# Linear self-attention, cross-attention and a top-two routed expert feed-forward layer

A Trainium2 kernel in raw Bass, and a series of changes to it. Each change is traced through the code, then its result is given.

The kernel runs one layer in three phases over batch pairs of 128 rows: linear self-attention, cross-attention over 1500 context positions, and a router with expert tiles. Each engine has its own instruction stream: SP loads and stores, Pool makes constants and gathers and scatters expert rows, PE multiplies and transposes into the banks of `PS`, and ACT and DVE move and transform the results. Large buffers such as `mid`, `turned`, `wide` and `arena` are reused under several views in later phases. All order between engines comes from counted semaphores, and `link` orders dependent DVE steps through `chain`. The router turns each chosen slot into one-hot rows `which` and values `what`, and PE multiplies them into the table from which the gather and scatter indices are made.

## The inputs

The reference program's inputs, by name, type and shape:

~~~text
x: float32 [32, 56, 128]
ctx_1024: float32 [32, 1500, 128]
L0_attn_Wq: float32 [128, 128]
L0_attn_Wk: float32 [128, 128]
L0_attn_Wv: float32 [128, 128]
L0_attn_Wo: float32 [128, 128]
L0_attn_bo: float32 [128]
L0_attn_proj: float32 [16, 32, 8]
L0_xattn_w_sim: float32 [384]
L0_xattn_b_sim: float32 [1]
L0_xattn_W_qv: float32 [512, 128]
L0_xattn_b_qv: float32 [128]
L0_ffn_Wr1: float32 [128, 64]
L0_ffn_br1: float32 [64]
L0_ffn_ln_scale: float32 [64]
L0_ffn_ln_bias: float32 [64]
L0_ffn_Wr2: float32 [64, 8]
L0_ffn_br2: float32 [8]
L0_ffn_W1: float32 [8, 128, 1024]
L0_ffn_b1: float32 [8, 1024]
L0_ffn_W2: float32 [8, 512, 128]
L0_ffn_b2: float32 [8, 128]
~~~

## The kernel

This version passes the check below. Parts that the changes do not touch are left out, as marked.

~~~python
from contextlib import ExitStack
import concourse.bass as bass
from concourse import mybir
F32 = mybir.dt.float32
BF16 = mybir.dt.bfloat16
I32 = mybir.dt.int32
U32 = mybir.dt.uint32
ALU = mybir.AluOpType
ACT = mybir.ActivationFunctionType
AX = mybir.AxisListType
P = 128
HALF = 64
def tiles(eng, count, ring, body, head=4):
    turns = (count - head - ring) // ring
    for t in range(head):
        body(t, t % ring)
    if turns > 0:
        with eng.Fori(head, head + ring * (turns - 1) + 1, ring) as t0:
            for k in range(ring):
                body(t0 + k, (head + k) % ring)
    for t in range(head + ring * max(turns, 0), count):
        body(t, t % ring)
def before(t, n):
    return isinstance(t, int) and t < n
def after(t, n, count):
    return isinstance(t, int) and t + n >= count
def build(nc, a, out):
    B, T, D = a["x"].shape
    J = a["ctx_1024"].shape[1]
    H, DK, M = 16, 8, 32
    HM = H * M
    PAIRS = B // 2
    CH = 12
    JP = J // CH
    CG = 4
    NG = CH // CG
    W = CG * JP
    QT = 4
    QW = QT * P
    CR = 4
    E = a["L0_ffn_W1"].shape[0]
    R1 = D // 2
    F = a["L0_ffn_W2"].shape[1]
    FT = F // P
    NT = PAIRS * P
    FULL = B * T // P
    NC = 2 * PAIRS // 4
    KT = 2 * B * T // P + E - 1
    assert (D, T, J, JP * CH) == (P, 56, 1500, J) and JP <= P and B * T % P == 0
    accd = [nc.dram_tensor(f"accumulated{i}", (NT, D), F32, kind="Internal").ap() for i in range(2)]
    x2d = nc.dram_tensor("x2_rows", (NT, D + E), F32, kind="Internal").ap()
    with ExitStack() as ctx:
        def sb(name, shape, dt=F32):
            return ctx.enter_context(nc.sbuf_tensor(name, shape, dt))
        def sem(name):
            return ctx.enter_context(nc.semaphore(name))
        PS = ctx.enter_context(nc.psum_tensor("PS", [P, 8, 512], F32))
# ... lines 58 to 102 left out
        rden = sb("rden", [P, 2, H])
        mg = sb("mg", [P, 2, P])
        mgT = sb("mgT", [P, 2, P])
        xb = sb("xb", [P, 4, P])
        wide = sb("wide", [P, 2, PAIRS, P])
        res, hqT = wide[:, 0], wide[:, 1]
        st = sb("st", [P, PAIRS, 6])
        mv = sb("mv", [P, PAIRS, 2])
        rstd = sb("rstd", [P, PAIRS])
        shift = sb("shift", [P, PAIRS])
        xn = sb("xn", [P, 2, P])
        rows = phi[:, :, :].rearrange("p k f -> p (k f)").rearrange("p (t i) -> p t i", i=P)
        tmpr = sb("tmpr", [P, P])
        arena = sb("arena", [P, CR * 2 * CH * P])
        cx = arena[:, :].rearrange("p (r b c d) -> p r b c d", r=CR, b=2, c=CH)
        turned = sb("turned", [P, 2 * 2 * J])
        cxT = turned[:, :].rearrange("p (u b j) -> p u b j", u=2, b=2)
        mid = sb("mid", [P, J + NG * 4 * P])
        ex = mid[:, 0:J]
        etT = mid[:, J:].rearrange("p (g c i) -> p g c i", g=NG, c=CG)
        xnT = sb("xnT", [P, PAIRS, P])
        xw = sb("xw", [P, 2, P])
        rs = sb("rs", [P, 2, 1])
        m3 = sb("m3", [P, NG])
        nm = sb("nm", [P, 2, 1])
# ... lines 128 to 138 left out
        x3 = res
        x4 = turned[:, 3 * PAIRS * R1:3 * PAIRS * R1 + NT].rearrange("p (t i) -> p t i", t=PAIRS)
        zT = mid[:, J:J + 2 * QW].rearrange("p (k i) -> p k i", k=2)
        x2 = xnT
        x2s = mid[:, 0:2 * QW].rearrange("p (k i) -> p k i", k=2)
        rt0, rt1, rt2 = (turned[:, i * PAIRS * R1:(i + 1) * PAIRS * R1].rearrange("p (t n) -> p t n", t=PAIRS)
                         for i in range(3))
        rstat = sb("rstat", [P, 3, PAIRS])
        hrT = mid[:, J:J + PAIRS // 2 * P].rearrange("p (q n) -> p q n", q=PAIRS // 2)
        lg = sb("lg", [P, PAIRS, E])
        top = sb("top", [P, PAIRS, 8])
# ... lines 150 to 157 left out
        tiles_e = sb("tiles_e", [P, E])
        base = sb("base", [P, 2, E])
        parts_e = sb("parts_e", [P, E, E])
        last_tile = sb("last_tile", [P, E])
        full = mid[:, KT * E:KT * E + E * FULL].rearrange("p (e n) -> p e n", e=E)
        slot = sb("slot", [P, PAIRS, E])
        sel = sb("sel", [P, 2, PAIRS, E])
        slu = sb("slu", [P, 3, 2 * PAIRS], U32)
        late_tile = mid[:, 0:KT * E].rearrange("p (k e) -> p k e", k=KT)
        ekf = sb("ekf", [P, KT])
        eki = sb("eki", [P, KT], I32)
        which = wide[:, 0].rearrange("p t i -> p (t i)").bitcast(BF16).rearrange("p (n i) -> p n i", i=P)
        what = turned[:, 0:2 * PAIRS * KT].bitcast(BF16).rearrange("p (n c k) -> p n c k", n=2 * PAIRS, c=2)
        hits = mid[:, KT * E + E * FULL:KT * (E + 2 * PAIRS) + E * FULL].rearrange("p (n k) -> p n k", k=KT)
        hi1 = sb("hi1", [P, 2 * PAIRS])
        minus_lo = sb("minus_lo", [P, NC])
        apart = mid[:, J + 512:J + 512 + NC * P].rearrange("p (n i) -> p n i", i=P)
        gates = sb("gates", [P, 2, PAIRS, E])
        w2s = arena[:, 0:E * FT * D].rearrange("p (e f d) -> p e f d", e=E, f=FT)
        w1t = arena[:, E * FT * D:E * FT * D + 4 * F].rearrange("p (u f) -> p u f", u=2)
        gidx = sb("gidx", [P, KT], U32)
        sidx = sb("sidx", [P, KT], U32)
        tmpk = sb("tmpk", [P, KT])
        tokk = sb("tokk", [P, KT])
        gs = sb("gs", [P, 2, 1], U32)
        ss = sb("ss", [P, 2, 1], U32)
        spare = sb("spare", [P, 1])
        xg = sb("xg", [P, 2, D + E])
        gk = sb("gk", [P, KT * E])
        xgT = sb("xgT", [P, 2, P])
        g2, gg = (turned[:, i * 2 * F:(i + 1) * 2 * F].rearrange("p (u f) -> p u f", u=2) for i in range(2))
        yb = sb("yb", [P, 2, P])
        ys = sb("ys", [P, 2, P])
        first_loaded = sem("first_loaded")
        consts_loaded = sem("consts_loaded")
        late_loaded = sem("late_loaded")
# ... lines 194 to 201 left out
        (a_qkv, a_feat, a_kv, a_phT, a_num, a_mT, a_wo, a_sq, a_exp, a_v, a_phTs, a_mTs, a_max, a_nrm, a_c, a_sub,
         a_kvm, a_dn, a_rc, a_mg, a_res, a_st, a_phi, a_xb) = (sem("a_" + n) for n in (
             "qkv feat kv phT num mT wo sq exp v phTs mTs max nrm c sub kvm dn rc mg res st phi xb").split())
        (b_T, b_evA, b_evD, b_S, b_mx, b_nm, b_exp, b_ET, b_etD, b_etA, b_pv, b_hq, b_HT, b_hqT, b_xn, b_rows, b_XT, b_xnT,
         b_xw, b_rs, b_rm, b_sum, b_rz) = (sem("b_" + n) for n in (
             "T evA evD S mx nm exp ET etD etA pv hq HT hqT xn rows XT xnT xw rs rm sum rz").split())
        h_tr, h_cp, h_sub, h_ex, h_w, h_wT, h_wcol, h_head, h_hcb, h_x3, h_x4 = (
            sem("h_" + n) for n in "tr cp sub ex w wT wcol head hcb x3 x4".split())
        c_mm, c_z, c_T = (sem("c_" + n) for n in "mm z T".split())
        d_xn, d_T, d_cp, d_h, d_rows, d_zero = (sem("d_" + n) for n in "xn T cp h rows zero".split())
        (r_hc, r_sq, r_vs, r_sd, r_nrm, r_sc, r_ln, r_lnD, r_ge, r_T, r_Tc, r_lg, r_dif, r_exp, r_chosen, r_first, r_gate, r_rank,
         r_hits, r_lo, r_apart, r_whichA, r_what, r_which, r_table, r_index, r_experts) = (sem("r_" + n) for n in (
# ... lines 214 to 224 left out
        def over_tiles(v):
            return v[:, :].unsqueeze(1).broadcast_to([P, QT, R1])
# ... lines 227 to 240 left out
        def experts(eng, first, count=1):
            return nc.values_load_multi_w_load_instructions(
                eki[0:1, bass.ds(first, count)], engines=[eng.engine], min_val=0, max_val=E - 1,
                skip_runtime_bounds_check_because="they are counted from 0 up and cut off at E - 1 when computed")[1]
        FIRST = [(projT[:, :], a["projT"]), (wqk[:, 0, :], a["L0_attn_Wq"]), (wqk[:, 1, :], a["L0_attn_Wk"])]
        CONSTS = [
# ... lines 247 to 249 left out
        LATE = [
            (wsim[:, :], a["wsimT"]), (w1_b[:, :], a["L0_xattn_w_sim"][0:D].partition_broadcast(P)),
            (bsim[:, :], a["L0_xattn_b_sim"].partition_broadcast(PAIRS)),
            (wqv[:, :, :], a["L0_xattn_W_qv"].rearrange("(k p) n -> p k n", p=P)),
            (bqv[:, :], a["L0_xattn_b_qv"].rearrange("(p a) -> p a", a=1)),
            (wr1[:, :], a["L0_ffn_Wr1"]),
            (wr2[0:R1, 0, :], a["L0_ffn_Wr2"]), (wr2[R1:P, 1, :], a["L0_ffn_Wr2"]),
            (br1_b[:, :], a["L0_ffn_br1"].partition_broadcast(P)),
            (lns_b[:, :], a["L0_ffn_ln_scale"].partition_broadcast(P)),
            (lnb_b[:, :], a["L0_ffn_ln_bias"].partition_broadcast(P)),
            (br2_b[:, :], a["L0_ffn_br2"].partition_broadcast(P)),
            (b2b[:, :, :], a["L0_ffn_b2"].partition_broadcast(P)), (b1c[:, :], a["b1T"]),
        ]
        ATTENTION_CONSTS = 12
        POOL_CONSTS = 23
        @block.sync
        def _(sp):
            for dst, src in FIRST:
                sp.dma_start(dst, src).then_inc(first_loaded, 16)
            for dst, src in CONSTS:
                sp.dma_start(dst, src).then_inc(consts_loaded, 16)
            def load_x(t, k):
                if not before(t, 2):
                    sp.wait_ge(a_feat, t - 1)
                    sp.wait_ge(a_xb, t - 1)
                sp.dma_start(xT[:, k, :].rearrange("p (b i) -> p b i", b=2)[:, :, 0:T],
                             a["xT"][:, t, :, :]).then_inc(xT_loaded[k], 16)
# ... lines 277 to 287 left out
            for p in range(CR):
                load_x(2 * p, 0)
                load_x(2 * p + 1, 1)
                load_ctx(p, p)
            sp.wait_ge(pool_consts, POOL_CONSTS)
            for dst, src in LATE:
                sp.dma_start(dst, src).then_inc(late_loaded, 16)
# ... lines 295 to 320 left out
                sp.wait_ge(o_y, q + 1)
                sp.wait_ge(o_yD, q + 1)
                for b in range(2):
                    sp.dma_start(out.rearrange("(t b) i d -> b i t d", b=2)[b][:, part],
                                 wide[b * HALF:b * HALF + T, 0, part]).then_inc(o_done, 16)
            sp.wait_ge(o_done, 32 * (PAIRS // QT))
        @block.gpsimd
        def _(pool):
            pool.memset(xT[:, :, :], 0.0).then_inc(pool_consts, 1)
            pool.memset(xn_in[:, :, :], 0.0).then_inc(pool_consts, 1)
            pool.memset(ident[:, :], 0.0).then_inc(pool_consts, 1)
            pool.memset(headmask[:, :], 1.0).then_inc(pool_consts, 1)
            pool.memset(kvmask[:, :, :, :, :].rearrange("p a b h c -> p (a b) h c"), 1.0).then_inc(pool_consts, 1)
            pool.memset(vv[:, :, :, :, :, :], 0.0).then_inc(pool_consts, 1)
            pool.memset(eps6[:, :], 1e-6).then_inc(pool_consts, 1)
            pool.wait_ge(pool_consts, 7)
            pool.affine_select(out=headmask[:, :], in_=headmask[:, :], compare_op=ALU.is_ge, fill=0.0, base=0,
                               pattern=[[-DK, H]], channel_multiplier=1).then_inc(pool_consts, 1)
            pool.affine_select(out=ident[:, :], in_=ident[:, :], compare_op=ALU.not_equal, fill=1.0, base=0,
                               pattern=[[-1, P]], channel_multiplier=1).then_inc(pool_consts, 1)
            pool.affine_select(out=kvmask[:, :, :, :, :].rearrange("p a b h c -> p (a b) h c"), in_=kvmask[:, :, :, :, :].rearrange("p a b h c -> p (a b) h c"), compare_op=ALU.is_ge, fill=0.0, base=0,
                               pattern=[[0, 8], [-M, 4], [0, DK + 1]], channel_multiplier=1).then_inc(pool_consts, 1)
            pool.wait_ge(pool_consts, 10)
            pool.affine_select(out=headmask[:, :], in_=headmask[:, :], compare_op=ALU.is_ge, fill=0.0, base=DK - 1,
                               pattern=[[DK, H]], channel_multiplier=-1).then_inc(pool_consts, 1)
            pool.affine_select(out=kvmask[:, :, :, :, :].rearrange("p a b h c -> p (a b) h c"), in_=kvmask[:, :, :, :, :].rearrange("p a b h c -> p (a b) h c"), compare_op=ALU.is_ge, fill=0.0,
                               base=M - 1, pattern=[[0, 8], [M, 4], [0, DK + 1]],
                               channel_multiplier=-1).then_inc(pool_consts, 1)
            pool.memset(wr2[:, :, :], 0.0).then_inc(pool_consts, 1)
            pool.memset(eps5[:, :], 1e-5).then_inc(pool_consts, 1)
            pool.memset(one[:, :], 1.0).then_inc(pool_consts, 1)
            pool.memset(ba[:, :, :], 0.0).then_inc(pool_consts, 1)
            pool.memset(ones_bf[:, :], 1.0).then_inc(pool_consts, 1)
            pool.memset(below[:, :], 1.0).then_inc(pool_consts, 1)
            pool.memset(zero[:, :], 0.0).then_inc(pool_consts, 1)
            pool.iota(iota[:, :], [[1, P]], base=0, channel_multiplier=0,
                      allow_small_or_imprecise_dtypes=True).then_inc(pool_consts, 1)
            pool.iota(iota1[:, :], [[1, KT]], base=1, channel_multiplier=0,
                      allow_small_or_imprecise_dtypes=True).then_inc(pool_consts, 1)
            pool.iota(line1[:, :], [[0, 1]], base=1, channel_multiplier=1,
                      allow_small_or_imprecise_dtypes=True).then_inc(pool_consts, 1)
            pool.wait_ge(pool_consts, 22)
            pool.affine_select(out=below[:, :], in_=below[:, :], compare_op=ALU.is_ge, fill=0.0, base=-1,
                               pattern=[[1, P]], channel_multiplier=-1).then_inc(pool_consts, 1)
            pool.wait_ge(consts_loaded, 16 * len(CONSTS))
            def attention(t, k):
                x = k % 2
                pool.wait_ge(x_loaded[x], 16 * (t - x) + 32)
                if not before(t, 4):
                    pool.wait_ge(a_res, t - 3)
                pool.tensor_tensor(xb[:, k], xn_in[:, x], bo_b[:, :], ALU.add).then_inc(a_xb, 1)
                if not before(t, 1):
                    key_epsilon(t - 1, 1 - x)
            def key_epsilon(t, x):
                pool.wait_ge(a_exp, t + 1)
                pool.tensor_tensor(phi[:, x, HM:2 * HM], phi[:, x, HM:2 * HM], eps6[:, :].broadcast_to([P, HM]),
                                   ALU.add).then_inc(a_phi, 1)
            tiles(pool, PAIRS, 4, attention)
            key_epsilon(PAIRS - 1, 1)
            def products(p):
                pool.wait_ge(b_hqT, p + 1)
                pool.tensor_tensor(x3[:, p], xnT[:, p], hqT[:, p], ALU.mult).then_inc(h_x3, 1)
            def cross(p, k):
                pool.wait_ge(b_xn, p + 1)
                pool.tensor_copy(rows[:, p], xn[:, k % 2]).then_inc(b_rows, 1)
                pool.wait_ge(b_nm, p + 1)
                pool.wait_ge(b_rs, p + 1)
# ... lines 388 to 421 left out
            def copy_gather_index(k, u):
                if not before(k, 2):
                    pool.wait_ge(gathered[u], 8 * (k - u))
                pool.tensor_copy(gs[:, u], gidx[:, bass.ds(k, 1)]).then_inc(f_gs, 1)
            def copy_scatter_index(k, u):
                if before(k, 1):
                    pool.wait_ge(r_index, 2)
                if not before(k, 2):
                    pool.wait_ge(added[u], 8 * (k - u))
                pool.tensor_copy(ss[:, u], sidx[:, bass.ds(k, 1)]).then_inc(f_ss, 1)
            LAG = 5
            def gather(k, u):
# ... lines 434 to 448 left out
            def expert_tile(k, u, last=False):
                gather(k, u)
                if before(k, LAG):
                    copy_gather_index(k + 1, 1 - u)
                else:
                    scatter(k - LAG, (u - LAG) % 2, last)
            pool.wait_ge(r_index, 1)
            pool.wait_ge(d_rows, 32)
            pool.wait_ge(d_gates, 16)
# ... lines 458 to 469 left out
        def _(act):
            for i in range(2):
                act.wait_ge(composite, i + 1)
                act.activation(wfeat[:, i], psF[:, i * HM:(i + 1) * HM], ACT.Copy,
                               scale=float(DK) ** -0.5).then_inc(composite_sb, 1)
            act.wait_ge(pool_consts, ATTENTION_CONSTS)
            def features(t, k):
                act.wait_ge(a_sub, 2 * t + 2)
                act.activation(phi[:, k], phi[:, k], ACT.Exp).then_inc(a_exp, 1)
            def phT_copy(t, k):
                act.wait_ge(a_phT, t + 1)
                if not before(t, 2):
                    act.wait_ge(a_num, t - 1)
                act.activation(phT[:, k], psT, ACT.Identity, bias=eps6[:, :]).then_inc(a_phTs, 1)
            def mT_copy(t, k):
                act.wait_ge(a_mT, t + 1)
                if not before(t, 2):
                    act.wait_ge(a_wo, t - 1)
                act.activation(mgT[:, k], psW[:, 0:P], ACT.Copy).then_inc(a_mTs, 1)
            def attention(t, k):
# ... lines 490 to 492 left out
                if not before(t, 2):
                    act.wait_ge(a_nrm, t - 1)
                act.activation(sq[:, k], psQ[:, 0:2 * P], ACT.Square, scale=float(2 * DK) ** -0.5).then_inc(a_sq, 1)
                if not before(t, 2):
                    act.wait_ge(a_kv, t - 1)
# ... lines 498 to 509 left out
            def ready_table(function):
                act.activation(spare[:, :], eps6[:, :], function)
            def deviations(n, first, end):
                act.wait_ge(ln_ag, n)
                act.activation(rstd[:, first:end], mv[:, first:end, 1], ACT.Sqrt, bias=eps5[:, :]).then_inc(ln_sd, 1)
            def turned_x(p):
                act.wait_ge(b_XT, p + 1)
                act.activation(xnT[:, p], psO, ACT.Copy).then_inc(b_xnT, 1)
            def turned_ctx(p, u, g):
                act.wait_ge(b_T, 6 * p + g + 1)
                if g == 0 and not before(p, 2):
                    act.wait_ge(b_S, NG * (p - 1))
                act.activation(cxT[:, u, g // 3, g % 3 * W:(g % 3 + 1) * W], psC[:, 0], ACT.Copy).then_inc(b_evA, 1)
            def hq_turned(p):
                act.wait_ge(b_HT, p + 1)
                act.activation(hqT[:, p], psO, ACT.Copy).then_inc(b_hqT, 1)
# ... lines 526 to 534 left out
            def cross(p, k):
# ... lines 536 to 556 left out
                if not before(p, 1):
                    act.wait_ge(b_HT, p)
                act.activation(hq[:, :], psO, ACT.Copy, scale=rz[:, u]).then_inc(b_hq, 1)
            mT_copy(PAIRS - 2, 0)
            act.wait_ge(pool_consts, POOL_CONSTS)
            turned_ctx(0, 0, 0)
            turned_ctx(0, 0, 2)
# ... lines 564 to 584 left out
            def deviations_z(q):
                part = slice(q * QT, (q + 1) * QT)
                act.wait_ge(ln_ag, q + 2)
                act.activation(rstd[:, part], mv[:, part, 1], ACT.Sqrt, bias=eps5[:, :]).then_inc(ln_sd, 1)
            def x2_rows(q):
                act.wait_ge(ln_sh, q + 1)
                for t in range(q * QT, (q + 1) * QT):
                    last = act.activation(x2[:, t], PS[:, 4 + q, t % QT * P:(t % QT + 1) * P], ACT.Identity,
                                          bias=shift[:, t:t + 1], scale=rstd[:, t:t + 1])
                last.then_inc(d_xn, 1)
            def x2_turned(q):
                act.wait_ge(d_T, q + 1)
                if q >= 2:
                    act.wait_ge(d_h, q - 1)
                act.activation(x2s[:, q % 2], PS[:, q, :], ACT.Copy).then_inc(d_cp, 1)
            def squares(q):
                part = slice(q * QT, (q + 1) * QT)
                act.wait_ge(r_hc, q + 1)
                act.activation(rt1[:, part], rt0[:, part], ACT.Square).then_inc(r_sq, 1)
            def deviations_h(q):
                part = slice(q * QT, (q + 1) * QT)
                act.wait_ge(r_vs, q + 1)
                act.activation(rstat[:, 1, part], rstat[:, 1, part], ACT.Sqrt, bias=eps6[:, :],
                               scale=1.0 / R1).then_inc(r_sd, 1)
            deviations_z(0)
            x2_rows(0)
# ... lines 611 to 629 left out
                part = slice(i * PAIRS // 2, (i + 1) * PAIRS // 2)
                act.wait_ge(r_ln, 2 + i)
                if i == 1:
                    act.wait_ge(r_lnD, 1)
                act.activation(rt1[:, part], rt0[:, part], ACT.Gelu_apprx_tanh).then_inc(r_ge, 1)
            for i in range(2):
                act.wait_ge(r_T, i + 1)
                act.activation(hrT[:, i * QT:(i + 1) * QT].rearrange("p q n -> p (q n)"), PS[:, i, :],
                               ACT.Copy).then_inc(r_Tc, 1)
            act.wait_ge(r_dif, 1)
            act.activation(pw[:, 1], pw[:, 0], ACT.Exp).then_inc(r_exp, 1)
            ready_table(ACT.Gelu_apprx_tanh)
            act.wait_ge(r_lo, 1)
            for n in range(NC):
                last = act.activation(apart[:, n], iota[:, :], ACT.Abs, bias=minus_lo[:, n:n + 1])
            last.then_inc(r_apart, 1)
            act.wait_ge(r_apart, 1)
            act.activation(which[:, 3 * NC:4 * NC], apart, ACT.Relu, bias=one[:, :], scale=-1.0).then_inc(r_whichA, 1)
            def rows_turned(k, u):
                act.wait_ge(f_X, k + 1)
                if not before(k, 2):
                    act.wait_ge(f_H1, k - 1)
                act.activation(xgT[:, u], psX[:, u], ACT.Copy).then_inc(f_xT, 1)
            def gate_weights(k, u, e):
                if not before(k, 2):
                    act.wait_ge(f_H2, k - 1)
                act.activation(w1t[:, u, F:2 * F], w1s[:, e, F:2 * F], ACT.Copy).then_inc(f_wA, 1)
            def gelus(k, u, e):
                act.wait_ge(f_H2, k + 1)
                if not before(k, 2):
                    act.wait_ge(f_g, k - 1)
                for c in range(FT):
                    last = act.activation(g2[:, u, c * P:(c + 1) * P], PS[:, 2 + 2 * u, c * P:(c + 1) * P],
                                          ACT.Gelu_apprx_tanh, bias=b1c[:, bass.ds(e * 2 * FT + FT + c, 1)])
                last.then_inc(f_ge, 1)
            def expert_tile(k, u, last=False):
# ... lines 666 to 679 left out
            def last_rows(q):
                act.wait_ge(ln_sh, q + 5)
                for t in range(q * QT + QT // 2, (q + 1) * QT):
                    last = act.activation(wide[:, 0, t], x2[:, t], ACT.Identity, bias=shift[:, t:t + 1], scale=rstd[:, t:t + 1])
                last.then_inc(o_y, 1)
# ... lines 685 to 690 left out
        def _(pe):
# ... lines 692 to 724 left out
            def turn_merged(t, k):
                pe.wait_ge(a_mg, t + 1)
                if not before(t, 1):
                    pe.wait_ge(a_res, t)
                pe.transpose(psW[:, 0:P], mg[:, k], ident[:, :]).then_inc(a_mT, 1)
            def out_projection(t, k):
                pe.wait_ge(a_mTs, t + 1)
                pe.matmul(psW[:, P:2 * P], mgT[:, k], woT[:, :], start=True, stop=True).then_inc(a_wo, 1)
# ... lines 733 to 754 left out
            def turn_x(p, u):
# ... lines 756 to 758 left out
                elif p == 1:
                    pe.wait_ge(b_xnT, 1)
                pe.transpose(psO, xn[:, u], ident[:, :]).then_inc(b_XT, 1)
            def turn_ctx(p, k, g):
                if g == 0:
                    pe.wait_ge(ctx_loaded[k], 16 * (p - k) + 64)
                if g >= 2 or not before(p, 1):
                    pe.wait_ge(b_evD if g % 2 else b_evA, 3 * p + g // 2)
                for c in range(CG):
                    last = pe.transpose(psC[:, g % 2, c * JP:(c + 1) * JP], cx[0:JP, k, g // 3, (g % 3) * CG + c],
                                        ident[0:JP, 0:JP])
                last.then_inc(b_T, 1)
            def turn_exp(p, g):
# ... lines 772 to 774 left out
                elif not before(p, 1):
                    pe.wait_ge(b_etD, 2 * p) if g == 0 else pe.wait_ge(b_etA, p)
                for c in range(CG):
                    j = g * W + c * JP
# ... lines 779 to 792 left out
            def turn_hq(p):
                pe.wait_ge(b_hq, p + 1)
                pe.transpose(psO, hq[:, :], ident[:, :]).then_inc(b_HT, 1)
# ... lines 796 to 808 left out
                def next_ctx(g):
                    if not after(p, 2, PAIRS):
                        turn_ctx(p + 2, (k + 2) % CR, g)
                def next_similarities(g):
                    if not after(p, 1, PAIRS):
                        similarities(p + 1, 1 - u, g)
# ... lines 815 to 873 left out
            def product(q, parts):
                part = slice(q * QT, (q + 1) * QT)
                for i, x in parts:
                    last = pe.matmul(PS[:, q, :], wqv[:, i], x[:, part].rearrange("p t i -> p (t i)"), start=(i == 0),
                                     stop=(i == 3))
                return last
            def heads(q):
                for t in range(q * QT, (q + 1) * QT):
                    last = pe.matmul(PS[:, 4 + q, t % QT * 2:t % QT * 2 + 2], rows[:, t], wcol[:, t], start=True, stop=True)
                last.then_inc(h_head, 1)
            def with_heads(q):
                pe.wait_ge(h_x4, q + 1)
                product(q, [(3, x4)]).then_inc(c_mm, 1)
            def turn_z(q):
                pe.wait_ge(c_z, q + 1)
                for k in range(QT):
                    last = pe.transpose(PS[:, 4 + q, k * P:(k + 1) * P], zT[:, q % 2, k * P:(k + 1) * P], ident[:, :])
                last.then_inc(c_T, 1)
            def turn_x2(q):
                pe.wait_ge(d_xn, q + 1)
                for k in range(QT):
                    last = pe.transpose(PS[:, q, k * P:(k + 1) * P], x2[:, q * QT + k], ident[:, :])
                last.then_inc(d_T, 1)
            def router(q):
                pe.wait_ge(d_cp, q + 1)
                for k in range(QT):
                    last = pe.matmul(PS[:, 4 + q, k * R1:(k + 1) * R1], x2s[:, q % 2, k * P:(k + 1) * P], wr1[:, :],
                                     start=True, stop=True)
                last.then_inc(d_h, 1)
# ... lines 903 to 944 left out
                if q % QT == 0:
                    pe.wait_ge(r_Tc, q // QT + 1)
                last = pe.matmul(PS[:, 6 + q // QT, 2 * q * E:(2 * q + 2) * E], hrT[:, q],
                                 wr2[:, :, :].rearrange("p a e -> p (a e)"), start=True, stop=True)
                if q % QT == QT - 1:
                    last.then_inc(r_lg, 1)
            pe.wait_ge(r_chosen, 1)
            pe.matmul(PS[:, 0, 0:E], below[:, :], in_row[:, :], start=True, stop=True)
            pe.matmul(PS[:, 0, E:2 * E], ones_bf[:, :], in_row[:, :], start=True, stop=True).then_inc(r_rank, 1)
            for n in range(2 * PAIRS):
                if n % NC == 0:
                    pe.wait_ge(r_what, 2 * (n // NC + 1))
                    if n < 3 * NC:
                        pe.wait_ge(r_which, n // NC + 1)
                    else:
                        pe.wait_ge(r_whichA, 1)
                last = pe.matmul(PS[:, 7, 0:2 * KT], which[:, n], what[:, n].rearrange("p c k -> p (c k)"),
                                 start=(n == 0), stop=(n == 2 * PAIRS - 1))
            last.then_inc(r_table, 1)
            def turn_rows(k, u):
                pe.wait_ge(gathered[u], 8 * (k - u) + 16)
                if not before(k, 2):
                    pe.wait_ge(f_xT, k - 1)
                pe.transpose(psX[:, u], xg[:, u, 0:D], ident[:, :]).then_inc(f_X, 1)
            def up(k, u):
                pe.wait_ge(f_xT, k + 1)
                for half, weights, done, free in ((1, f_wA, f_H2, f_ge), (0, f_wD, f_H1, f_g)):
                    pe.wait_ge(weights, k + 1)
# ... lines 973 to 987 left out
            def expert_tile(k, u, last=False):
                if not last:
                    turn_rows(k + 1, 1 - u)
                up(k, u)
                if not before(k, 1):
                    down(k - 1, 1 - u, *experts(pe, k - 1))
# ... lines 994 to 1000 left out
        def _(dve):
            steps = [0]
            def link(ins):
                steps[0] += 1
                ins.then_inc(chain, 1)
                dve.wait_ge(chain, steps[0])
# ... lines 1007 to 1014 left out
            def keep_kv(t, k):
                dve.wait_ge(a_kv, t + 1)
                if not before(t, 2):
                    dve.wait_ge(a_num, t - 1)
                dve.tensor_tensor(kvs[:, k].rearrange("p g b c -> p (g b c)"), PS[:, 4, 0:2 * H * (DK + 1)],
                                  kvmask[:, :, :, :, :].rearrange("p g b h c -> p (g b h c)"), ALU.mult).then_inc(a_kvm, 1)
            def merged(t, k):
                dve.wait_ge(a_num, t + 1)
                dve.tensor_scalar(den[:, k], num[:, :, DK], M * 1e-6, None, ALU.add).then_inc(a_dn, 1)
                dve.wait_ge(a_dn, t + 1)
                dve.reciprocal(rden[:, k], den[:, k]).then_inc(a_rc, 1)
# ... lines 1026 to 1030 left out
            def residual(t, k):
                dve.wait_ge(a_wo, t + 1)
                dve.wait_ge(a_xb, t + 1)
                dve.tensor_tensor(res[:, t], psW[:, P:2 * P], xb[:, k], ALU.add).then_inc(a_res, 1)
                dve.wait_ge(a_res, t + 1)
                dve.bn_stats(st[:, t], res[:, t]).then_inc(a_st, 1)
            def attention(t, r):
# ... lines 1038 to 1044 left out
                for i, ready in enumerate((a_featQ, a_feat)):
                    dve.wait_ge(ready, t + 1)
                    dve.tensor_reduce(mx[:, k, i * H:(i + 1) * H], feat[:, i * H:(i + 1) * H], AX.X,
                                      ALU.max).then_inc(a_max, 1)
                if not before(t, 2):
                    merged(t - 2, k)
# ... lines 1051 to 1063 left out
            def moments(first, end):
                for t in range(first, end):
                    last = dve.bn_aggr(mv[:, t], st[:, t])
                return last
            def inverse_deviations(n, first, end):
                dve.wait_ge(ln_sd, n)
                link(dve.reciprocal(rstd[:, first:end], rstd[:, first:end]))
            def norm1(p, u):
                if not before(p, 2):
                    dve.wait_ge(b_XT, p - 1)
                    dve.wait_ge(b_rows, p - 1)
                dve.tensor_scalar(xn[:, u], res[:, p], mv[:, p, 0:1], rstd[:, bass.ds(p, 1)], ALU.subtract,
                                  ALU.mult).then_inc(b_xn, 1)
            def row_term(p, u):
                dve.wait_ge(b_xn, p + 1)
                if not before(p, 2):
                    dve.wait_ge(b_rm, p - 1)
                if not before(p, 1):
                    dve.wait_ge(b_rs, p)
                dve.scalar_tensor_tensor(out=tmpr[:, :], in0=xn[:, u], scalar=1.0, in1=w1_b[:, :], op0=ALU.mult,
                                         op1=ALU.mult, accum_out=rs[:, u]).then_inc(b_rs, 1)
            def similarity_weights(p, u):
                dve.wait_ge(b_xnT, p + 1)
                if not before(p, 2):
                    dve.wait_ge(b_S, NG * (p - 1))
                dve.tensor_scalar(xw[:, u], xnT[:, p], wsim[:, 2:3], wsim[:, 1:2], ALU.mult, ALU.add).then_inc(b_xw, 1)
            def turned_ctx(p, u, g):
                dve.wait_ge(b_T, 6 * p + g + 1)
                if g == 1 and not before(p, 2):
                    dve.wait_ge(b_S, NG * (p - 1))
                dve.tensor_copy(cxT[:, u, g // 3, g % 3 * W:(g % 3 + 1) * W], psC[:, 1]).then_inc(b_evD, 1)
            def maxima(p, g):
                dve.wait_ge(b_S, NG * p + g + 1)
                if g == 0 and not before(p, 1):
                    dve.wait_ge(b_nm, p)
                dve.tensor_reduce(m3[:, g:g + 1], psS[:, g], AX.X, ALU.max).then_inc(b_mx, 1)
            def row_maxima(p, u):
                dve.wait_ge(b_mx, NG * p + NG)
                if not before(p, 2):
                    dve.wait_ge(b_rm, p - 1)
                    dve.wait_ge(b_exp, NG * (p - 1))
                dve.tensor_reduce(nm[:, u], m3[:, :], AX.X, ALU.max, negate=True).then_inc(b_nm, 1)
            def turned_exp(p, g):
                dve.wait_ge(b_ET, NG * p + g + 1)
                if g == 0 and not before(p, 1):
                    dve.wait_ge(b_pv, p)
                dve.tensor_copy(etT[0:JP, g], psE[0:JP, 0].rearrange("p (c i) -> p c i", c=CG)).then_inc(b_etD, 1)
# ... lines 1111 to 1188 left out
            def keep_heads(q):
                dve.wait_ge(h_head, q + 1)
                dve.tensor_copy(hcb[:, 2 * q * QT:2 * (q + 1) * QT], PS[:, 4 + q, 0:2 * QT]).then_inc(h_hcb, 1)
# ... lines 1192 to 1198 left out
            def z_stats(q):
                dve.wait_ge(c_T, q + 1)
                for t in range(q * QT, (q + 1) * QT):
                    last = dve.bn_stats(st[:, t], PS[:, 4 + q, t % QT * P:(t % QT + 1) * P])
                link(last)
                moments(q * QT, (q + 1) * QT).then_inc(ln_ag, 1)
            def norm2(q):
                part = slice(q * QT, (q + 1) * QT)
                inverse_deviations(q + 2, q * QT, (q + 1) * QT)
                dve.scalar_tensor_tensor(out=shift[:, part], in0=mv[:, part, 0], scalar=-1.0, in1=rstd[:, part],
                                         op0=ALU.mult, op1=ALU.mult).then_inc(ln_sh, 1)
            def over_units(v):
                return v.unsqueeze(2).broadcast_to([P, QT, R1])
# ... lines 1212 to 1220 left out
            def variance(q):
                part = slice(q * QT, (q + 1) * QT)
                dve.wait_ge(r_sq, q + 1)
                dve.tensor_reduce(rstat[:, 1, part], rt1[:, part], AX.X, ALU.add).then_inc(r_vs, 1)
            def normed(q):
                part = slice(q * QT, (q + 1) * QT)
                dve.wait_ge(r_sd, q + 1)
                link(dve.reciprocal(rstat[:, 2, part], rstat[:, 1, part]))
                dve.tensor_tensor(rt0[:, part], rt0[:, part], over_units(rstat[:, 2, part]), ALU.mult).then_inc(r_nrm, 1)
# ... lines 1230 to 1276 left out
            def places(i):
                for t in range(i * PAIRS // 2, (i + 1) * PAIRS // 2):
                    last = dve.max_index(topi[:, t], top[:, t], lg[:, t])
                return last
# ... lines 1281 to 1306 left out
            link(dve.tensor_tensor(parts_e[:, :, :], earlier[:, :, :], tiles_e[:, :].unsqueeze(1).broadcast_to([P, E, E]),
                                   ALU.mult))
            link(dve.tensor_reduce(base[:, 0], parts_e[:, :, :], AX.X, ALU.add))
            link(dve.tensor_tensor(base[:, 1], PS[:, 0, 0:E], base[:, 0], ALU.add))
            link(dve.tensor_tensor(slot[:, :, :], scan[:, 0, 7:7 + PAIRS],
                                   base[:, 1].unsqueeze(1).broadcast_to([P, PAIRS, E]), ALU.add))
            link(dve.tensor_tensor(sel[:, :, :, :], oh[:, :, :, :], slot[:, :, :].unsqueeze(1).broadcast_to([P, 2, PAIRS, E]),
                                   ALU.mult))
            with nc.allow_low_precision(reason="one whole number and zeros"):
                link(dve.tensor_reduce(slu[:, 0], sel[:, :, :, :].rearrange("p a t e -> p (a t) e"), AX.X, ALU.add))
            dve.tensor_scalar(slu[:, 1], slu[:, 0], P - 1, None, ALU.bitwise_and)
            link(dve.tensor_scalar(slu[:, 2], slu[:, 0], 7, None, ALU.logical_shift_right))
            dve.tensor_scalar(minus_lo[:, :], slu[:, 1, 3 * NC:4 * NC], -1.0, None, ALU.mult).then_inc(r_lo, 1)
            link(dve.tensor_scalar(hi1[:, :], slu[:, 2], 1.0, real[:, :], ALU.add, ALU.mult))
            for c in range(4):
                part = slice(c * NC, (c + 1) * NC)
                dve.tensor_tensor(hits[:, part], hi1[:, part].unsqueeze(2).broadcast_to([P, NC, KT]),
                                  iota1[:, :].unsqueeze(1).broadcast_to([P, NC, KT]), ALU.is_equal).then_inc(r_hits, 1)
            for c in range(3):
                part = slice(c * NC, (c + 1) * NC)
                dve.tensor_tensor(which[:, part], slu[:, 1, part].unsqueeze(2).broadcast_to([P, NC, P]),
                                  iota[:, :].unsqueeze(1).broadcast_to([P, NC, P]), ALU.is_equal).then_inc(r_which, 1)
            link(dve.scalar_tensor_tensor(out=last_tile[:, :], in0=base[:, 0], scalar=1.0 / P, in1=tiles_e[:, :],
                                          op0=ALU.mult, op1=ALU.add))
            link(dve.tensor_tensor(late_tile, iota[:, 0:KT].unsqueeze(2).broadcast_to([P, KT, E]),
                                   last_tile[:, :].unsqueeze(1).broadcast_to([P, KT, E]), ALU.is_ge))
            dve.wait_ge(r_table, 1)
            table = PS[:, 7, 0:2 * KT].rearrange("p (c k) -> p c k", c=2)
            link(dve.tensor_scalar(tokk[:, :], table[:, 0], -1.0, float(PAIRS), ALU.add, ALU.mult))
            link(dve.tensor_tensor(tokk[:, :], tokk[:, :], table[:, 1], ALU.add))
            dve.tensor_scalar(gidx[:, :], tokk[:, :], 0.0, None, ALU.max).then_inc(r_index, 1)
            link(dve.tensor_reduce(ekf[:, :], late_tile, AX.X, ALU.add))
            dve.tensor_scalar(eki[:, :], ekf[:, :], float(E - 1), None, ALU.min).then_inc(r_experts, 1)
            link(dve.tensor_scalar(tmpk[:, :], table[:, 0], 0.0, float(2 * NT), ALU.is_equal, ALU.mult))
            dve.tensor_tensor(sidx[:, :], tokk[:, :], tmpk[:, :], ALU.add).then_inc(r_index, 1)
            def weights(k, u, e):
                if not before(k, 2):
                    dve.wait_ge(f_H1, k - 1)
                dve.tensor_copy(w1t[:, u, 0:F], w1s[:, e, 0:F]).then_inc(f_wD, 1)
            def gated(k, u, e):
                dve.wait_ge(f_H1, k + 1)
                dve.wait_ge(f_ge, k + 1)
                if not before(k, 2):
                    dve.wait_ge(f_Y, k - 1)
                for c in range(FT):
                    part = slice(c * P, (c + 1) * P)
                    last = dve.scalar_tensor_tensor(out=gg[:, u, part], in0=PS[:, 1 + 2 * u, part],
# ... lines 1354 to 1356 left out
            def result(k, u, e):
# ... lines 1358 to 1362 left out
                if not before(k, 2):
                    dve.wait_ge(added[u], 8 * (k - u))
                dve.tensor_scalar(ys[:, u], yb[:, u], gk[:, bass.ds(k * E + e, 1)], None, ALU.mult).then_inc(f_ys, 1)
            def keep_gates(k, u):
                dve.wait_ge(gathered[u], 8 * (k - u) + 16)
                dve.tensor_copy(gk[:, bass.ds(k * E, E)], xg[:, u, D:]).then_inc(f_gk, 1)
            def expert_tile(k, u, last=False):
                back = 0 if before(k, 2) else 2
                e = experts(dve, k - back, back + (1 if last else 2))
                if not last:
# ... lines 1373 to 1407 left out
def kernel(**inputs):
# ... lines 1409 to 1412 left out
    B, T, D = given["x"].shape
# ... lines 1414 to 1425 left out
    for n, v in given.items():
        v = np.ascontiguousarray(v)
        arrays["in_" + n] = v
        aps[n] = nc.dram_tensor("in_" + n, v.shape, mybir.dt.from_np(v.dtype), kind="ExternalInput").ap()
    out = nc.dram_tensor("out_0", (B, T, D), mybir.dt.float32, kind="ExternalOutput").ap()
# ... lines 1431 to 1433 left out
~~~

## The check

Each version is built for the chip and then run in the instruction-level simulator with its race detector on. The run must end, and the outputs must be finite and agree with the reference within bounds. A version can fail by a data race (a PSUM bank conflict among them), a semaphore race, a deadlock, NaN or inf, wrong values, a read of memory that it has not written, or a refusal by the build. The simulator fills memory that was never written with NaN and refuses most reads of bytes that still belong to an earlier tile.

## Change 1, to the kernel above

~~~diff
--- before.py
+++ after.py
@@ -171,7 +171,7 @@
         hits = mid[:, KT * E + E * FULL:KT * (E + 2 * PAIRS) + E * FULL].rearrange("p (n k) -> p n k", k=KT)
         hi1 = sb("hi1", [P, 2 * PAIRS])
         minus_lo = sb("minus_lo", [P, NC])
-        apart = mid[:, J + 512:J + 512 + NC * P].rearrange("p (n i) -> p n i", i=P)
+        apart = mid[:, J:J + NC * P].rearrange("p (n i) -> p n i", i=P)
         gates = sb("gates", [P, 2, PAIRS, E])
         w2s = arena[:, 0:E * FT * D].rearrange("p (e f d) -> p e f d", e=E, f=FT)
         w1t = arena[:, E * FT * D:E * FT * D + 4 * F].rearrange("p (u f) -> p u f", u=2)
@@ -261,7 +261,7 @@
             (b2b[:, :, :], a["L0_ffn_b2"].partition_broadcast(P)), (b1c[:, :], a["b1T"]),
         ]
         ATTENTION_CONSTS = 12
-        POOL_CONSTS = 23
+        POOL_CONSTS = 22
         @block.sync
         def _(sp):
             for dst, src in FIRST:
@@ -348,7 +348,6 @@
                                channel_multiplier=-1).then_inc(pool_consts, 1)
             pool.memset(wr2[:, :, :], 0.0).then_inc(pool_consts, 1)
             pool.memset(eps5[:, :], 1e-5).then_inc(pool_consts, 1)
-            pool.memset(one[:, :], 1.0).then_inc(pool_consts, 1)
             pool.memset(ba[:, :, :], 0.0).then_inc(pool_consts, 1)
             pool.memset(ones_bf[:, :], 1.0).then_inc(pool_consts, 1)
             pool.memset(below[:, :], 1.0).then_inc(pool_consts, 1)
~~~

The change moves `apart` from offset `J + 512` to offset `J` of `mid`, removes the Pool memset of `one`, and lowers `POOL_CONSTS` to 22. Two things are to be checked: whether the increments issued before `pool.wait_ge(pool_consts, 22)` are enough to satisfy it, and whether `one` is written before the `ACT.Relu` activation into `which` reads it as `bias`.

Each of Pool's setup instructions adds 1 to `pool_consts`. Seven memsets stand before `pool.wait_ge(pool_consts, 7)`, three `affine_select` make 10 and two more make 12. Then come memsets of `wr2`, `eps5`, `ba`, `ones_bf`, `below` and `zero`, which make 18, and three `iota`, which make 21. The next line is still `pool.wait_ge(pool_consts, 22)`. The twenty-second increment belongs to the `affine_select` on `below`, which stands behind that wait in Pool's own stream, so Pool waits for itself.

Pool's additions into `xb` also stand behind it. SP's `load_x` for pair 2 waits for `a_xb` to reach 1, so the loads stop, and ACT's wait for `POOL_CONSTS` is not met either. The run cannot end.

At the second place, the deleted memset gave `one` its 1.0, and the `ACT.Relu` still takes `bias=one[:, :]`. That activation stands after ACT's wait for `POOL_CONSTS`, so the deadlock is met first.

Verdict: it deadlocks.

Result: the version deadlocked.

~~~text
DeadlockException: Deadlock detected!
simulate(): machine quiescent with 23 timeline(s) still parked — deadlock:
  Core 0: PL waits for an instruction of its own.
  The program has branches, so an instruction said to be still to come may never run.
  Core 0: PL is stuck at I-378 (TensorScalarAffineSelect, kernel.py:362): pool_consts (Sem103) is 21 and must be >= 22. PL I-378 (TensorScalarAffineSelect, kernel.py:362) would add 1, but PL is stuck at it.
  Core 0: PE is stuck at I-2116 (Matmult, kernel.py:710): a_phi (Sem138) is 0 and must be >= 1. PL I-385 (TensorTensor, kernel.py:375) would add 1, but comes 4 instructions after I-378, where PL is stuck; 11 more instructions would add to it.
[cut]
~~~

## Change 2, to the kernel above

~~~diff
--- before.py
+++ after.py
@@ -171,7 +171,7 @@
         hits = mid[:, KT * E + E * FULL:KT * (E + 2 * PAIRS) + E * FULL].rearrange("p (n k) -> p n k", k=KT)
         hi1 = sb("hi1", [P, 2 * PAIRS])
         minus_lo = sb("minus_lo", [P, NC])
-        apart = mid[:, J + 512:J + 512 + NC * P].rearrange("p (n i) -> p n i", i=P)
+        apart = mid[:, J:J + NC * P].rearrange("p (n i) -> p n i", i=P)
         gates = sb("gates", [P, 2, PAIRS, E])
         w2s = arena[:, 0:E * FT * D].rearrange("p (e f d) -> p e f d", e=E, f=FT)
         w1t = arena[:, E * FT * D:E * FT * D + 4 * F].rearrange("p (u f) -> p u f", u=2)
~~~

The change moves `apart` within `mid` so that it starts at offset `J` instead of `J + 512`, keeping its size. Two things are to be checked: whether every matmul that reads `hrT` has finished before the `ACT.Abs` activations released by `r_lo` write `apart`, and whether the new range of `apart` is disjoint from `hits`, `full` and `late_tile`.

`hrT` starts at J in `mid`. The two copies counted by `r_Tc` write its blocks 0 to 3 and 4 to 7, which fill PAIRS // 2 blocks, so PAIRS is 16. The old range from `J + 512` already lay over blocks 4 to 7. The new one adds blocks 0 to 3, whose matmuls PE issues earlier. The Trainium skill's page on TensorE states that matmuls complete in program order, so the order that protects the later blocks protects these too.

B is 32, so FULL is 14. `max_index` looks up the 8 values of `top` among `E` logits, so E is at least 8. With E at 8, KT is 35: `late_tile` ends at 280, `full` at 392 and `hits` at 1512, and a larger E only lengthens them. J is 1500, so `apart` begins on the last twelve columns of `hits`.

DVE raises `r_lo` and afterwards writes `hits` in four parts, the last of which holds those columns. ACT's first `ACT.Abs` waits only for `r_lo` and writes them too. Between these DVE instructions stands only a `chain` wait, so the two writes are unordered.

Verdict: it fails with a data race.

Result: the version failed with a data race.

~~~text
RaceCondition: Single-core race (core 0)
WRITE(mid) without proper synchronization with prior op WRITE(mid) which is Activation instruction #301, but this WRITE is only synchronized with Activation instructions through #299.
Prior Instruction I-1569 : ACT Activation wait:S[r_lo]>=1 out=[dt.float32@mid_set+1500:[[3036, 128], [1, 128]]] in=[dt.float32@iota_set:[[128, 128], [1, 128]], dt.float32@minus_lo_set:[[8, 128], [1, 1]], 1, 0] func=ActivationFunctionType.Abs 
Current Instruction I-5587 : DVE TensorTensor out=[dt.float32@mid_set+1232:[[3036, 128], [1, 280]]] in=[dt.float32@hi1_set+24:[[32, 128], [1, 8], [0, 35]], dt.float32@iota1_set:[[35, 128], [0, 8], [1, 35]]] op=AluOpType.is_equal  update:S[r_hits]++1
~~~

## Change 3, to the kernel above

~~~diff
--- before.py
+++ after.py
@@ -112,7 +112,7 @@
         shift = sb("shift", [P, PAIRS])
         xn = sb("xn", [P, 2, P])
         rows = phi[:, :, :].rearrange("p k f -> p (k f)").rearrange("p (t i) -> p t i", i=P)
-        tmpr = sb("tmpr", [P, P])
+        term_products = sb("term_products", [P, P])
         arena = sb("arena", [P, CR * 2 * CH * P])
         cx = arena[:, :].rearrange("p (r b c d) -> p r b c d", r=CR, b=2, c=CH)
         turned = sb("turned", [P, 2 * 2 * J])
@@ -177,8 +177,8 @@
         w1t = arena[:, E * FT * D:E * FT * D + 4 * F].rearrange("p (u f) -> p u f", u=2)
         gidx = sb("gidx", [P, KT], U32)
         sidx = sb("sidx", [P, KT], U32)
-        tmpk = sb("tmpk", [P, KT])
-        tokk = sb("tokk", [P, KT])
+        beyond = sb("beyond", [P, KT])
+        slot_token = sb("slot_token", [P, KT])
         gs = sb("gs", [P, 2, 1], U32)
         ss = sb("ss", [P, 2, 1], U32)
         spare = sb("spare", [P, 1])
@@ -330,7 +330,8 @@
             pool.memset(xn_in[:, :, :], 0.0).then_inc(pool_consts, 1)
             pool.memset(ident[:, :], 0.0).then_inc(pool_consts, 1)
             pool.memset(headmask[:, :], 1.0).then_inc(pool_consts, 1)
-            pool.memset(kvmask[:, :, :, :, :].rearrange("p a b h c -> p (a b) h c"), 1.0).then_inc(pool_consts, 1)
+            kvmask_heads = kvmask[:, :, :, :, :].rearrange("p a b h c -> p (a b) h c")
+            pool.memset(kvmask_heads, 1.0).then_inc(pool_consts, 1)
             pool.memset(vv[:, :, :, :, :, :], 0.0).then_inc(pool_consts, 1)
             pool.memset(eps6[:, :], 1e-6).then_inc(pool_consts, 1)
             pool.wait_ge(pool_consts, 7)
@@ -338,17 +339,16 @@
                                pattern=[[-DK, H]], channel_multiplier=1).then_inc(pool_consts, 1)
             pool.affine_select(out=ident[:, :], in_=ident[:, :], compare_op=ALU.not_equal, fill=1.0, base=0,
                                pattern=[[-1, P]], channel_multiplier=1).then_inc(pool_consts, 1)
-            pool.affine_select(out=kvmask[:, :, :, :, :].rearrange("p a b h c -> p (a b) h c"), in_=kvmask[:, :, :, :, :].rearrange("p a b h c -> p (a b) h c"), compare_op=ALU.is_ge, fill=0.0, base=0,
+            pool.affine_select(out=kvmask_heads, in_=kvmask_heads, compare_op=ALU.is_ge, fill=0.0, base=0,
                                pattern=[[0, 8], [-M, 4], [0, DK + 1]], channel_multiplier=1).then_inc(pool_consts, 1)
             pool.wait_ge(pool_consts, 10)
             pool.affine_select(out=headmask[:, :], in_=headmask[:, :], compare_op=ALU.is_ge, fill=0.0, base=DK - 1,
                                pattern=[[DK, H]], channel_multiplier=-1).then_inc(pool_consts, 1)
-            pool.affine_select(out=kvmask[:, :, :, :, :].rearrange("p a b h c -> p (a b) h c"), in_=kvmask[:, :, :, :, :].rearrange("p a b h c -> p (a b) h c"), compare_op=ALU.is_ge, fill=0.0,
+            pool.affine_select(out=kvmask_heads, in_=kvmask_heads, compare_op=ALU.is_ge, fill=0.0,
                                base=M - 1, pattern=[[0, 8], [M, 4], [0, DK + 1]],
                                channel_multiplier=-1).then_inc(pool_consts, 1)
             pool.memset(wr2[:, :, :], 0.0).then_inc(pool_consts, 1)
             pool.memset(eps5[:, :], 1e-5).then_inc(pool_consts, 1)
-            pool.memset(one[:, :], 1.0).then_inc(pool_consts, 1)
             pool.memset(ba[:, :, :], 0.0).then_inc(pool_consts, 1)
             pool.memset(ones_bf[:, :], 1.0).then_inc(pool_consts, 1)
             pool.memset(below[:, :], 1.0).then_inc(pool_consts, 1)
@@ -359,7 +359,7 @@
                       allow_small_or_imprecise_dtypes=True).then_inc(pool_consts, 1)
             pool.iota(line1[:, :], [[0, 1]], base=1, channel_multiplier=1,
                       allow_small_or_imprecise_dtypes=True).then_inc(pool_consts, 1)
-            pool.wait_ge(pool_consts, 22)
+            pool.wait_ge(pool_consts, 21)
             pool.affine_select(out=below[:, :], in_=below[:, :], compare_op=ALU.is_ge, fill=0.0, base=-1,
                                pattern=[[1, P]], channel_multiplier=-1).then_inc(pool_consts, 1)
             pool.wait_ge(consts_loaded, 16 * len(CONSTS))
@@ -1080,7 +1080,7 @@
                     dve.wait_ge(b_rm, p - 1)
                 if not before(p, 1):
                     dve.wait_ge(b_rs, p)
-                dve.scalar_tensor_tensor(out=tmpr[:, :], in0=xn[:, u], scalar=1.0, in1=w1_b[:, :], op0=ALU.mult,
+                dve.scalar_tensor_tensor(out=term_products[:, :], in0=xn[:, u], scalar=1.0, in1=w1_b[:, :], op0=ALU.mult,
                                          op1=ALU.mult, accum_out=rs[:, u]).then_inc(b_rs, 1)
             def similarity_weights(p, u):
                 dve.wait_ge(b_xnT, p + 1)
@@ -1332,13 +1332,13 @@
                                    last_tile[:, :].unsqueeze(1).broadcast_to([P, KT, E]), ALU.is_ge))
             dve.wait_ge(r_table, 1)
             table = PS[:, 7, 0:2 * KT].rearrange("p (c k) -> p c k", c=2)
-            link(dve.tensor_scalar(tokk[:, :], table[:, 0], -1.0, float(PAIRS), ALU.add, ALU.mult))
-            link(dve.tensor_tensor(tokk[:, :], tokk[:, :], table[:, 1], ALU.add))
-            dve.tensor_scalar(gidx[:, :], tokk[:, :], 0.0, None, ALU.max).then_inc(r_index, 1)
+            link(dve.tensor_scalar(slot_token[:, :], table[:, 0], -1.0, float(PAIRS), ALU.add, ALU.mult))
+            link(dve.tensor_tensor(slot_token[:, :], slot_token[:, :], table[:, 1], ALU.add))
+            dve.tensor_scalar(gidx[:, :], slot_token[:, :], 0.0, None, ALU.max).then_inc(r_index, 1)
             link(dve.tensor_reduce(ekf[:, :], late_tile, AX.X, ALU.add))
             dve.tensor_scalar(eki[:, :], ekf[:, :], float(E - 1), None, ALU.min).then_inc(r_experts, 1)
-            link(dve.tensor_scalar(tmpk[:, :], table[:, 0], 0.0, float(2 * NT), ALU.is_equal, ALU.mult))
-            dve.tensor_tensor(sidx[:, :], tokk[:, :], tmpk[:, :], ALU.add).then_inc(r_index, 1)
+            link(dve.tensor_scalar(beyond[:, :], table[:, 0], 0.0, float(2 * NT), ALU.is_equal, ALU.mult))
+            dve.tensor_tensor(sidx[:, :], slot_token[:, :], beyond[:, :], ALU.add).then_inc(r_index, 1)
             def weights(k, u, e):
                 if not before(k, 2):
                     dve.wait_ge(f_H1, k - 1)
~~~

The change renames `tmpr`, `tmpk` and `tokk`, gives the rearranged `kvmask` a name, drops the memset of `one`, and lowers the Pool engine's wait from 22 to 21. Two things are to be checked: whether `one` is written before the `ACT.Relu` activation takes it as `bias`, and whether `pool_consts` reaches the value of `POOL_CONSTS` that `sp` and `act` wait for.

`pool.memset(one[:, :], 1.0)` set `one`, and the diff deletes it. The `ACT.Relu` into `which[:, 3 * NC:4 * NC]` keeps `bias=one[:, :]`, so its bias has lost the write that gave it 1.0. In ACT's program that activation stands after `act.wait_ge(pool_consts, POOL_CONSTS)`, so the second place decides whether it is reached.

Pool's increments now run: seven memsets, three `affine_select` for 10, two more for 12, six memsets for 18, three `iota` for 21. The lowered `pool.wait_ge(pool_consts, 21)` is met, and the `affine_select` on `below` brings the count to 22. Pool then leaves the block for `consts_loaded` and its attention tiles.

`POOL_CONSTS` is still 23. After the four turns of `for p in range(CR)`, which load pairs 0 to 7, SP stops at `sp.wait_ge(pool_consts, POOL_CONSTS)` with 22. The block's increments are spent, so `LATE` and everything behind it in SP's stream never start. ACT's wait for the same value cannot pass either. The deadlock comes before the read of `one`.

Verdict: it deadlocks.

Result: the version deadlocked.

~~~text
DeadlockException: Deadlock detected!
simulate(): machine quiescent with 5 timeline(s) still parked — deadlock:
  The program has branches, so an instruction said to be still to come may never run.
  Core 0: SP is stuck at I-114 (DMACopy, kernel.py:294): pool_consts (Sem103) is 22 and must be >= 23. Everything found on this core that adds to it has run; PL I-378 (TensorScalarAffineSelect, kernel.py:363) is the last in program order.
  Core 0: PL is stuck at I-405 (RegisterAlu, just before kernel.py:371): x_loaded0 (Sem109) is 128 and must be >= 160. SP I-148 (DMACopy, kernel.py:278) would add 16, but comes 21 instructions after I-114, where SP is stuck; 1 more instruction would add to it.
[cut]
~~~
